# A change to a kernel

A Trainium2 kernel in raw Bass. Each change is traced through the code before it is run; then its result is given, and at the end why.

## The inputs

From the reference program:

~~~python
kernel_name = 'mk_pixart_resid_d2_seqx_r8_7ea5da'
~~~

The reference program's inputs, by name, type and shape:

~~~text
x: float32 [2, 512, 128]
cond_1024: float32 [2, 128]
ctx_1024: float32 [2, 77, 128]
mask_BxS_bf0: bool [2, 512]
mask_BxS2_bf0: bool [2, 77]
L0_xcond_attn1_wq: float32 [128, 1024]
L0_xcond_attn1_wk: float32 [128, 1024]
L0_xcond_attn1_wv: float32 [128, 1024]
L0_xcond_attn1_wo: float32 [1024, 128]
L0_xcond_attn1_bo: float32 [128]
L0_xcond_attn2_wq: float32 [128, 1024]
L0_xcond_attn2_wk: float32 [128, 1024]
L0_xcond_attn2_wv: float32 [128, 1024]
L0_xcond_attn2_wo: float32 [1024, 128]
L0_xcond_attn2_bo: float32 [128]
L0_xcond_ff_w1: float32 [128, 1024]
L0_xcond_ff_b1: float32 [1024]
L0_xcond_ff_w2: float32 [512, 128]
L0_xcond_ff_b2: float32 [128]
L0_xcond_norm1_w: float32 [128, 256]
L0_xcond_norm1_b: float32 [256]
L0_xcond_norm2_w: float32 [128, 256]
L0_xcond_norm2_b: float32 [256]
L0_xcond_norm3_w: float32 [128, 256]
L0_xcond_norm3_b: float32 [256]
L0_ffn_positions: int32 [128]
L0_ffn_theta: float32 [32]
L0_ffn_gamma1: float32 [128]
L0_ffn_gamma2: float32 [128]
L0_ffn_q_w: float32 [128, 1024]
L0_ffn_q_b: float32 [1024]
L0_ffn_k_w: float32 [128, 1024]
L0_ffn_k_b: float32 [1024]
L0_ffn_v_w: float32 [128, 1024]
L0_ffn_v_b: float32 [1024]
L0_ffn_o_w: float32 [1024, 128]
L0_ffn_o_b: float32 [128]
L0_ffn_router_w: float32 [128, 31]
L0_ffn_router_b: float32 [31]
L0_ffn_sh_w1: float32 [128, 128]
L0_ffn_sh_b1: float32 [128]
L0_ffn_sh_w2: float32 [128, 128]
L0_ffn_sh_b2: float32 [128]
L0_ffn_re_w1: float32 [31, 128, 128]
L0_ffn_re_b1: float32 [31, 128]
L0_ffn_re_w2: float32 [31, 128, 128]
L0_ffn_re_b2: float32 [31, 128]
L1_xcond_n1_w: float32 [6, 256, 128]
L1_xcond_n1_b: float32 [6, 256]
L1_xcond_n2_w: float32 [6, 256, 128]
L1_xcond_n2_b: float32 [6, 256]
L1_xcond_n3_w: float32 [6, 256, 128]
L1_xcond_n3_b: float32 [6, 256]
L1_xcond_qkv_w: float32 [6, 384, 128]
L1_xcond_so_w: float32 [6, 128, 128]
L1_xcond_cq_w: float32 [6, 128, 128]
L1_xcond_ck_w: float32 [6, 128, 128]
L1_xcond_cv_w: float32 [6, 128, 128]
L1_xcond_co_w: float32 [6, 128, 128]
L1_xcond_f1_w: float32 [6, 512, 128]
L1_xcond_f1_b: float32 [6, 512]
L1_xcond_f2_w: float32 [6, 128, 512]
L1_xcond_f2_b: float32 [6, 128]
L1_ffn_gate_w: float32 [64, 128]
L1_ffn_gate_bias: float32 [64]
L1_ffn_We_gate: float32 [64, 128, 64]
L1_ffn_We_up: float32 [64, 128, 64]
L1_ffn_We_down: float32 [64, 64, 128]
L1_ffn_Ws_gate: float32 [128, 64]
L1_ffn_Ws_up: float32 [128, 64]
L1_ffn_Ws_down: float32 [64, 128]
~~~

## The kernel

This version passes the check below. Parts that the changes do not touch are left out, as marked.

~~~python
from contextlib import ExitStack
import numpy as np
import concourse.bass as bass
from concourse import mybir
ALU = mybir.AluOpType
ACT = mybir.ActivationFunctionType
AX = mybir.AxisListType
F32 = mybir.dt.float32
BF16 = mybir.dt.bfloat16
I32 = mybir.dt.int32
U8 = mybir.dt.uint8
P = 128
B = 2
S = 512
TB = S // P
T = B * TB
CTX = 77
H = 16
DH = 64
PAIRS = H // 2
LAYERS = 6
HD = 8
# ... lines 23 to 35 left out
PAIR_D = E_D // 2
class Chain:
    def __init__(self, eng, sem):
        self.eng, self.sem, self.base, self.n = eng, sem, 0, 0
# ... lines 40 to 43 left out
    def after(self, ins):
        self.step(ins)
        self.eng.wait_ge(self.sem, self.base + self.n)
# ... lines 47 to 97 left out
    for bank in banks:
        last = pe.matmul(m.ps[:, bank, :], lhsT=m.zero[:, 0:P], rhs=m.zero[:], start=False, stop=True)
# ... lines 100 to 102 left out
def build(nc, a, debug=None):
    ctx = ExitStack()
    with ctx:
# ... lines 106 to 108 left out
        def sem(name):
            taken.append(nc.alloc_semaphore(name=name))
            return taken[-1]
# ... lines 112 to 116 left out
        m.sb, m.sem = sb, sem
# ... lines 118 to 120 left out
        m.hT = sb("hT", [P, B, S])
# ... lines 122 to 127 left out
        m.ident = sb("ident", [P, P])
        m.identb = sb("identb", [P, P], BF16)
        m.zero = sb("zero", [1, S], BF16)
        m.condT = sb("condT", [P, B])
        m.ctxT = sb("ctxT", [P, B, CTX])
# ... lines 133 to 135 left out
        m.ps = ctx.enter_context(nc.psum_tensor("ps", [P, 8, 512], F32))
        m.big = sb("big", [P, E_MOE * EW])
        m.pair = sb("pair", [P, 4 * S])
        m.cn = sb("cn", [P, T * P])
# ... lines 140 to 179 left out
        last = pe.matmul(emb[:, k, :], lhsT=normw[:, k * P:(k + 1) * P], rhs=m.condT[:], start=True, stop=True)
    last.then_inc(done, 1)
class Opening:
# ... lines 183 to 216 left out
        for one in (m.ident, m.identb):
# ... lines 218 to 237 left out
    def copy(self, act, b, bank):
        act.wait_ge(self.outer[b].turned, 1)
        self.outer[b].copy(act, bank).then_inc(self.outer[b].hT_ready, 1)
# ... lines 241 to 254 left out
    def angles(self, dve, part):
        TWO_PI = 6.283185307179586
        C1 = 6.28125
        C2 = float(np.uint32(np.float32(TWO_PI - C1).view(np.uint32) & 0xFFFFF000).view(np.float32))
# ... lines 259 to 299 left out
def norm_block(nc, m, name, k=None, first=None, add_row=None, rms_row=None, to_y=False,
               first_only=False, loads=None, later=None):
    order = m.sem(name + "_order")
    xn_ready, turned, hT_ready = m.sem(name + "_xn"), m.sem(name + "_turned"), m.sem(name + "_hT")
    emb_done, tables = m.sem(name + "_emb"), m.sem(name + "_tables")
    with nc.Block() as block:
# ... lines 306 to 308 left out
        def _(dve):
# ... lines 310 to 313 left out
            source = m.x if first_only else m.y
# ... lines 315 to 334 left out
        def _(act):
# ... lines 336 to 343 left out
            for b in range(B):
# ... lines 345 to 347 left out
                else:
                    act.activation(m.hT[:, b, :], m.ps[:, b, :], ACT.Identity, bias=m.aff[:, k, 1, b:b + 1],
                                   scale=m.aff[:, k, 0, b:b + 1]).then_inc(hT_ready, 1)
class Norm:
# ... lines 352 to 354 left out
        self.order, self.xn_ready, self.turned, self.hT_ready = \
# ... lines 356 to 366 left out
    def root(self, dve, part):
        m, c = self.m, self.c
        if part == 0:
            seed_steps(c, dve, m, TB, self.rms_row is not None)
        else:
            y, t, u, v = m.rs[:, 0:TB], m.lnt[:, 0:TB], m.lnu[:, 0:TB], m.lnv[:, 0:TB]
            c.after(dve.tensor_tensor(t, y, y, ALU.mult))
            c.after(dve.scalar_tensor_tensor(u, t, -0.5, v, ALU.mult, ALU.mult))
            c.after(dve.scalar_tensor_tensor(y, u, 1.5, y, ALU.add, ALU.mult))
# ... lines 376 to 390 left out
    def turn(self, pe, out):
        m, b = self.m, self.b
        pe.wait_ge(self.xn_ready, 1)
        for t in range(TB):
            last = pe.transpose(out[:, t * P:(t + 1) * P], m.xn[:, b * TB + t, :], m.ident[:])
        return last
    def copy(self, act, source):
        m, b, k = self.m, self.b, self.k
        if k is None:
            return act.activation(m.hT[:, b, :], source, ACT.Copy)
        return act.activation(m.hT[:, b, :], source, ACT.Identity, bias=m.aff[:, k, 1, b:b + 1],
                              scale=m.aff[:, k, 0, b:b + 1])
def self_attention_block(nc, m, name, w, w_loaded, rope=None, bias=None, tail=None, opening=None):
    causal = rope is not None
    sem = lambda s: m.sem(f"{name}_{s}")
    roped, q_ready, k_ready = sem("roped"), sem("q_ready"), sem("k_ready")
    s_done, max_done, exp_done, inverted, p_ready = \
        (sem(s) for s in ("s_done", "max_done", "exp_done", "inverted", "p_ready"))
    pv_done, cT_ready = sem("pv_done"), sem("cT_ready")
    ring = Mem()
    ring.filled = {bank: sem(f"filled{bank}") for bank in (4, 5, 7)}
    ring.emptied = {bank: sem(f"emptied{bank}") for bank in (4, 5, 7)}
    filled, emptied, place = ring.filled, ring.emptied, {}
    WQ, WK, WV, WO, WQR, WKR = (P * i for i in range(6))
    N = B * PAIRS
    STEPS = N * TB
    SCALE = 0.125
    S_BANK, PV_BANK, RING = 0, 6, (4, 5, 7)
    keys = lambda t: (t + 1) * P if causal else S
    first_q = lambda kt: kt * P if causal else 0
    half = lambda h: slice(DH * h, DH * (h + 1))
    ps = m.ps
# ... lines 423 to 425 left out
    def turned(i):
# ... lines 427 to 430 left out
    def arrived(eng, key):
        bank, use = place[key]
        eng.wait_ge(filled[bank], use)
        return bank
    def drained(eng, key):
        bank, use = place[key]
        eng.wait_ge(emptied[bank], use)
    ring.arrived, ring.drained = arrived, drained
    with nc.sbuf_tensor(name + "_q", [P, 3, S], F32) as qT, \
            nc.sbuf_tensor(name + "_k", [P, 3, S], F32) as kT, \
            nc.sbuf_tensor(name + "_rot", [P, 2, 2, S], F32) as rot, \
            nc.sbuf_tensor(name + "_v", [P, 4, TB, P], F32) as v, \
            nc.sbuf_tensor(name + "_nm", [P, 2, 2], F32) as nm, \
            nc.sbuf_tensor(name + "_sums", [P, 2, 2], F32) as sums, \
            nc.sbuf_tensor(name + "_inv", [P, 2, 2], F32) as inv, \
            nc.sbuf_tensor(name + "_p", [P, 2, 2, S], F32) as prob, \
            nc.sbuf_tensor(name + "_pT", [P, 2, TB, 2, S], F32) as probT, \
            nc.sbuf_tensor(name + "_cT", [P, 2, S], F32) as cT, nc.Block() as block:
# ... lines 449 to 466 left out
        def _(pe):
            hT = lambda n: m.hT[:, n // PAIRS, :]
            weight = lambda n, col: w[:, n % PAIRS, col:col + P]
            uses, turns, begun = dict.fromkeys(RING, 0), [], []
            def fill(key):
                bank = RING[len(turns) % len(RING)]
                turns.append(key)
                uses[bank] += 1
                place[key] = bank, uses[bank]
                if uses[bank] > 1:
                    pe.wait_ge(emptied[bank], uses[bank] - 1)
                return bank
# ... lines 479 to 515 left out
            def turn(i):
# ... lines 517 to 577 left out
        def _(act):
# ... lines 579 to 584 left out
            def exps(i):
                n, t = divmod(i, TB)
                act.wait_ge(max_done, i + 1)
                if i >= 2:
                    for key, _ in turned(i - 2):
                        arrived(act, key)
                for h in range(2):
                    act.activation(prob[:, i % 2, h, 0:keys(t)], ps[:, S_BANK + 2 * (i % 2) + h, 0:keys(t)], ACT.Exp,
                                   bias=nm[:, i % 2, h:h + 1], accum_out=sums[:, i % 2, h:h + 1]).then_inc(exp_done, 1)
            def copy_turned(i):
                n, t = divmod(i, TB)
                if t == 0 and n >= 2:
                    act.wait_ge(pv_done, (n - 1) * TB)
# ... lines 598 to 603 left out
            def copy_context(n):
                act.wait_ge(pv_done, (n + 1) * TB)
# ... lines 606 to 612 left out
                ins.then_inc(cT_ready, 1)
# ... lines 614 to 619 left out
            for i in range(STEPS):
# ... lines 621 to 628 left out
                if opening is not None and (n, t) == (PAIRS - 4, 3):
                    bank = arrived(act, "turn_norm")
                    opening.outer[1].copy(act, ps[:, bank, :]).then_inc(emptied[bank], 1)
# ... lines 632 to 636 left out
        def _(dve):
# ... lines 638 to 640 left out
            def copy_qk(n, i):
                bank = arrived(dve, ("qk"[i], n))
                if n >= 3:
                    dve.wait_ge(s_done, (n - 2) * TB)
# ... lines 645 to 649 left out
            def rotate(n, i, r):
                bank = arrived(dve, (pieces[2 * i + r], n))
                if n and r == 0:
                    dve.wait_ge((q_ready, k_ready)[i], n)
# ... lines 654 to 657 left out
            def take(n, what):
                if rope is None:
                    copy_qk(n, "qk".index(what))
                else:
                    rotate(n, *divmod(pieces.index(what), 2))
            def row_max(i):
                n, t = divmod(i, TB)
                first = S_BANK + 2 * (i % 2)
                dve.wait_ge(s_done, i + 1)
                dve.tensor_reduce(nm[:, i % 2, :], ps[:, first:first + 2, 0:keys(t)], AX.X, ALU.max, negate=True)\
                    .then_inc(max_done, 1)
            def weights(i):
                n, t = divmod(i, TB)
                dve.wait_ge(exp_done, 2 * (i + 1))
                c.after(dve.reciprocal(inv[:, i % 2, :], sums[:, i % 2, :]))
                for h in range(2):
                    row = prob[:, i % 2, h, 0:keys(t)]
                    dve.tensor_scalar(row, row, inv[:, i % 2, h:h + 1], None, ALU.mult).then_inc(p_ready, 1)
            def add_out(n):
                bank = arrived(dve, ("out", n))
                if n % PAIRS:
                    drained(dve, ("out", n - 1))
                b = n // PAIRS
                y = m.y[:, b * TB:(b + 1) * TB, :]
                dve.tensor_tensor(y, y, ps[:, bank, :].rearrange("p (t d) -> p t d", t=TB), ALU.add)\
                    .then_inc(emptied[bank], 1)
            for what in pieces:
                take(0, what)
            row_max(0)
            row_max(1)
            weights(0)
            for what in pieces:
                take(1, what)
            for i in range(STEPS):
                n, t = divmod(i, TB)
                if n + 2 < N and t in (1, 2):
                    for what in at_step[t - 1]:
                        take(n + 2, what)
                if i + 2 < STEPS:
                    row_max(i + 2)
                if i + 1 < STEPS:
                    weights(i + 1)
                if t == 0 and n >= 3:
                    add_out(n - 3)
                    if n - 3 == PAIRS - 1 and tail is not None:
                        drained(dve, ("out", PAIRS - 1))
                if opening is not None:
                    if (n, t) == (4, 2):
                        drained(dve, ("out", 1))
                    opening.later(dve, n, t)
                if tail is not None:
# ... lines 709 to 965 stand in the diff
        sp.dma_start(w[:, p0:p1, :], source[:, p0:p1, :]).then_inc(loaded, 16)
def stage_a(nc, a, m):
    w1_loaded = [m.sem(f"A1_w_loaded{i}") for i in range(3)]
    w2_loaded = [m.sem(f"A2_w_loaded{i}") for i in range(3)]
    later_loaded = m.sem("later_loaded")
    C4 = 4
    sem = lambda s: m.sem("A3_" + s)
    loaded, g_done, a_done, gelu_done, u_ready, f_done, y_added = \
# ... lines 974 to 980 stand in the diff
            def loads(sp):
                load_pairs(sp, w_self, a["A1_w"], w1_loaded)
                load_pairs(sp, w_cross, a["A2_w"], w2_loaded)
                sp.dma_start(w1[:], a["A_w1"]).then_inc(loaded, 16)
                sp.dma_start(b1[:], a["A_b1"]).then_inc(loaded, 16)
                sp.dma_start(w2[:], a["A_w2"]).then_inc(loaded, 16)
                sp.dma_start(m.normw_later[:], a["norm_w"][:, 3 * 2 * P:21 * 2 * P]).then_inc(later_loaded, 16)
# ... lines 988 to 996 stand in the diff
        if (u, kt) == (PAIRS + 4, 3):
            bank = ring.fill("turn_tail")
            norm.turn(pe, norm.m.ps[:, bank, :]).then_inc(ring.filled[bank], 1)
    def scalar(act, u, kt, ring):
        if (u, kt) == (PAIRS + 4, 3):
            bank = ring.arrived(act, "turn_tail")
            norm.copy(act, norm.m.ps[:, bank, :]).then_inc(ring.emptied[bank], 1)
    def vector(dve, u, kt, ring):
        if (u, kt) == (PAIRS + 2, 1):
            norm.begin(dve)
            norm.stats(dve)
        for part in range(4):
            if (u, kt) == (PAIRS + 2 + (part + 2) // 4, (part + 2) % 4):
                norm.root(dve, part)
        if (u, kt) == (PAIRS + 3, 2):
            norm.apply(dve)
# ... lines 1013 to 1021 stand in the diff
        def _(sp):
# ... lines 1023 to 1031 stand in the diff
                    pe.wait_ge(head.hT_ready, 1)
                for i in range(C4):
                    n = b * C4 + i
                    if n >= 2:
                        pe.wait_ge(gelu_done, n - 1)
                    pe.matmul(m.ps[:, n % 2, :], lhsT=w1[:, (C4 + i) * P:(C4 + i + 1) * P], rhs=m.hT[:, b, :],
                              start=True, stop=True).then_inc(g_done, 1)
                    if n >= 2:
                        pe.wait_ge(u_ready, n - 1)
                    pe.matmul(m.ps[:, 2 + n % 2, :], lhsT=w1[:, i * P:(i + 1) * P], rhs=m.hT[:, b, :],
                              start=True, stop=True).then_inc(a_done, 1)
                if b == 0:
                    head.turn(pe, m.ps[:, 7, :]).then_inc(head.turned, 1)
# ... lines 1045 to 1051 left out
        @block.scalar
        def _(act):
            act.wait_ge(loaded, 48)
            for n in range(B * C4):
                act.wait_ge(g_done, n + 1)
                if n >= 2:
                    act.wait_ge(u_ready, n - 1)
                act.activation(g[:, n % 2, :], m.ps[:, n % 2, :], ACT.Gelu,
                               bias=b1[:, C4 + n % C4:C4 + n % C4 + 1]).then_inc(gelu_done, 1)
                if n == C4 - 1:
                    act.wait_ge(head.turned, 1)
# ... lines 1063 to 1072 stand in the diff
            for b in range(B):
                for i in range(C4):
                    n = b * C4 + i
                    dve.wait_ge(gelu_done, n + 1)
                    dve.wait_ge(a_done, n + 1)
                    dve.scalar_tensor_tensor(u[:, b, i, :], m.ps[:, 2 + n % 2, :], b1[:, i:i + 1], g[:, n % 2, :],
                                             ALU.add, ALU.mult).then_inc(u_ready, 1)
                    if n < 2:
                        head.root(dve, 2 * n)
                        head.root(dve, 2 * n + 1)
                    if n == 2:
                        head.apply(dve)
            c = Chain(dve, y_added)
# ... lines 1086 to 1091 left out
def stage_b(nc, a, m, e):
    w_loaded = m.sem("B_w_loaded")
    wa_loaded = [m.sem(f"B1_w_loaded{i}") for i in range(3)]
    def loads(sp):
        load_pairs(sp, wa, a["B_w"], wa_loaded)
        for i in range(E_MOE // B_CHUNK):
            part = slice(i * B_CHUNK, (i + 1) * B_CHUNK)
            sp.dma_start(e.w[:, part, :], a["B_ew"][part].rearrange("e p c -> p e c")).then_inc(w_loaded, 16)
        sp.dma_start(e.b2, a["B_b2"]).then_inc(w_loaded, 16)
        sp.dma_start(e.rw[:], a["B_rw"]).then_inc(w_loaded, 16)
        sp.dma_start(e.rb[:], a["B_rb"].rearrange("(o e) -> o e", o=1).broadcast_to([P, E_R])).then_inc(w_loaded, 16)
    with nc.sbuf_tensor("B1_w", [P, PAIRS, 6 * P], F32) as wa, \
            nc.sbuf_tensor("B3_small", [P, ROUTER_SMALL], F32) as small:
        norm_block(nc, m, "B0n", first=True, rms_row=R_G1, to_y=True, add_row=R_OB, loads=loads,
                   later=m.normw_later)
        tail = batch0_tail(m, e, Router(m, "B3", e, small, 0), w_loaded)
        self_attention_block(nc, m, "B1", wa, wa_loaded, rope=((m.cosq, m.sinq), (m.cos[:], m.sin[:])), bias=m.bias, tail=tail)
EXPERT_LOADS = E_MOE // B_CHUNK + 3
ROUTER_SMALL = TB * (E_R + 1 + 2 * TOPK_PAD + 8 + 1)
class Router(Norm):
    def __init__(self, m, name, e, small, b):
        super().__init__(m, name, b, rms_row=R_G2)
        self.e = e
        self.logits_done, self.l_ready, self.e_done, self.gates_ready, self.g_turned, self.gT_ready = \
            (m.sem(f"{name}_{s}") for s in ("logits_done", "l_ready", "e_done", "gates_ready", "g_turned", "gT_ready"))
# ... lines 1117 to 1122 left out
        self.nm, self.ssum = part(1), part(1)
# ... lines 1124 to 1130 left out
    def shift(self, dve, source):
        c = self.c
        c.step(dve.memset(self.aff[:, :, E_R:TOPK_PAD], -1.0))
        c.after(dve.tensor_tensor(self.lg, source[:, 0:TB * 32].rearrange("p (t e) -> p t e", e=32)[:, :, 0:E_R],
                                  self.e.rb[:].rearrange("p (o e) -> p o e", o=1).broadcast_to([P, TB, E_R]), ALU.add))
        c.after(dve.tensor_reduce(self.nm[:, :, 0], self.lg, AX.X, ALU.max))
        dve.tensor_tensor(self.lg, self.lg, self.nm.broadcast_to([P, TB, E_R]), ALU.subtract).then_inc(self.l_ready, 1)
    def exps(self, act):
        act.wait_ge(self.l_ready, 1)
        act.activation(self.aff[:, :, 0:E_R], self.lg, ACT.Exp).then_inc(self.e_done, 1)
# ... lines 1141 to 1163 left out
def batch0_tail(m, e, r, w_loaded):
    tail = Mem()
    ps = m.ps
    def tensor(pe, u, kt, ring):
        if (u, kt) == (PAIRS + 4, 3):
            bank = ring.fill("turn_tail")
            r.turn(pe, ps[:, bank, :]).then_inc(ring.filled[bank], 1)
        if (u, kt) == (PAIRS + 5, 1):
            pe.wait_ge(w_loaded, 16 * EXPERT_LOADS)
# ... lines 1173 to 1178 left out
    def scalar(act, u, kt, ring):
        if (u, kt) == (PAIRS + 4, 3):
            bank = ring.arrived(act, "turn_tail")
            r.copy(act, ps[:, bank, :]).then_inc(ring.emptied[bank], 1)
# ... lines 1183 to 1205 left out
    tail.tensor, tail.scalar, tail.vector = tensor, scalar, vector
# ... lines 1207 to 1214 left out
HALF = 64
# ... lines 1216 to 1412 left out
CONSTS_SMALL = 6
CONSTS = CONSTS_SMALL + 2
# ... lines 1415 to 1432 left out
D_STRIDE = 30
# ... lines 1434 to 1436 left out
def experts_plan():
    last = [(UNITS - B + b) * WINDOW + VECTOR[b]["FEED_BACK"][0] for b in range(B)]
    plan = {"PE": [], "ACT": [], "DVE": []}
    begin = 0
    for b in range(B):
# ... lines 1442 to 1450 left out
        for half in range(2):
            plan["DVE"].append((at + 114 + 14 * ROUTE_PARTS + 28 * half, "split_gates", b, half))
        begin = max(begin, at + D_EXPERTS)
        for e in range(STEPS_D + 1):
            place = begin + e * D_STRIDE
# ... lines 1456 to 1509 left out
    d.hT = flat[:, 0:2 * S].rearrange("p (b s) -> p b s", b=B)
# ... lines 1511 to 1559 left out
        nm, nmp = sb("nm", [P, 2, TB, 2, 2]), sb("nmp", [P, 2, TB, 8], BF16)
        nmT = sb("nmT", [8, 2, S], BF16)
        nmx, nmpx = sb("nmx", [P, TB, H]), sb("nmpx", [P, TB, 4, 2, H], BF16)
        nmTx = sb("nmTx", [P, S], BF16)
        prob = m.big[:, 0:8 * S].rearrange("p (i j k s) -> p i j k s", i=2, j=2, k=2)
# ... lines 1565 to 1578 left out
        cn = m.cn[:].rearrange("p (b t d) -> p b t d", b=B, d=P)
        cT = sb("cT", [P, S])
        qx = sb("qx", [P, S])
        rotx = m.hT
        hT = sb("hT", [P, S])
        ps = m.ps
        SCALE = 1.0 / float(np.sqrt(np.float32(HD)))
        S_BANK, ST_BANK, PV_BANK, RING = 0, 2, 4, (5, 6, 7)
# ... lines 1587 to 1601 left out
        w_loaded = (w_loaded0, w_loaded1)
# ... lines 1603 to 1608 left out
        y_added = m.sem("C_y_added")
# ... lines 1610 to 1614 left out
        filled = {0: filled0, 1: filled1, 2: filled2, 3: filled3, 4: filled4, 5: filled5, 6: filled6, 7: filled7}
        emptied = {0: emptied0, 1: emptied1, 2: emptied2, 3: emptied3, 4: emptied4, 5: emptied5, 6: emptied6, 7: emptied7}
        place = {}
        def arrived(eng, key):
            bank, use = place[key]
            eng.wait_ge(filled[bank], use)
            return bank
        def drained(eng, key):
            bank, use = place[key]
            eng.wait_ge(emptied[bank], use)
        layer = lambda n: n // B
        weight = lambda n, col: w[:, layer(n) % 2, col:col + P]
# ... lines 1627 to 1645 left out
                def fill(key):
                    turns.append(key)
                    return take(key, RING[(len(turns) - 1) % len(RING)])
# ... lines 1649 to 1658 left out
                def turn_max(n, q):
                    pe.wait_ge(nm_ready, n * QUADS + q + 1)
                    bank = fill(("nmT", n, q))
                    out = ps[0:8, bank, 0:S // 2].bitcast(BF16)
                    for t in range(TB):
                        last = pe.transpose(out[:, t * P:(t + 1) * P], nmp[:, q % 2, t, :], m.identb[:])
                    last.then_inc(filled[bank], 1)
# ... lines 1666 to 2131 left out
                def exps(n, j, hp):
                    q, kt, pq = tile_T_of(j)
                    g = n * 16 + j // 2
                    if g >= 2:
                        act.wait_ge(pv_done, g - 1)
                    bank = arrived(act, ("st", n, j, hp))
                    act.activation(prob[:, kt % 2, pq, 1 - hp, :], ps[:, bank, :], ACT.Exp, scale=SCALE)\
                        .then_inc(emptied[bank], 1)
# ... lines 2140 to 2142 left out
                def copy_max(n, q):
                    bank = arrived(act, ("nmT", n, q))
                    if n or q >= 2:
                        act.wait_ge(max_stacked, (n * QUADS + q - 1) * 32)
                    act.activation(nmT[:, q % 2, :], ps[0:8, bank, 0:S // 2].bitcast(BF16), ACT.Copy)\
                        .then_inc(emptied[bank], 1)
                def copy_context(c, k):
                    bank = arrived(act, ("cT", c, k))
                    act.activation(cT[:], ps[:, bank, :], ACT.Copy).then_inc(emptied[bank], 1)
# ... lines 2152 to 2297 left out
                def row_max(n, i, hp):
                    q, pq, t = tile_of(i)
                    bank = arrived(dve, ("s", n, i, hp))
                    dve.tensor_reduce(nm[:, q % 2, t, pq, hp:hp + 1], ps[:, bank, :], AX.X, ALU.max,
                                      negate=True).then_inc(emptied[bank], 1)
                def split_max(n, q):
                    drained(dve, ("s", n, 8 * q + 7, 1))
                    if n or q >= 2:
                        k = n * QUADS + q - 2
                        arrived(dve, ("nmT", k // QUADS, k % QUADS))
                    two = nmp[:, q % 2, :, :].rearrange("p t (h w k) -> p w t h k", h=2, w=2)
                    source = nm[:, q % 2, :, :, :].rearrange("p t k h -> p t h k")
                    c_.after(dve.tensor_copy(two[:, 0], source))
                    dve.tensor_tensor(two[:, 1], source, two[:, 0], ALU.subtract).then_inc(nm_ready, 1)
# ... lines 2312 to 2324 left out
                def add_out(c, k):
                    bank = arrived(dve, ("out", c, k))
                    dve.tensor_tensor(tiles(c), tiles(c), ps[:, bank, :].rearrange("p (t d) -> p t d", t=TB), ALU.add)\
                        .then_inc(emptied[bank], 1)
# ... lines 2329 to 2672 left out
    half = DH // 2
# ... lines 2674 to 2677 left out
    w1 = cat([i[f + "re_w1"], i[f + "sh_w1"][None]])
    w2 = cat([i[f + "re_w2"], i[f + "sh_w2"][None]])
    b1 = cat([i[f + "re_b1"], i[f + "sh_b1"][None]])
# ... lines 2681 to 2684 left out
    head, dim = 2 * (row % 8) + row // HALF, row % HALF // 8
    headx = 4 * (row % 32 // HD) + row // 32
    dimx = row % HD
    place, turned = head * HD + dim, head * HD + rolled(dim)
# ... lines 2689 to 2720 left out
~~~

## The check

Each version is built for the chip and then run in the instruction-level simulator with its race detector on. The run must end, and the outputs must be finite and agree with the reference within bounds. A version can fail by a data race, a semaphore race, a deadlock, NaN or inf, wrong values, a read of memory that it has not written, or a refusal by the build. The simulator fills memory that was never written with NaN and refuses most reads of bytes that still belong to an earlier tile.

## Change 1, to the kernel above

~~~diff
--- before.py
+++ after.py
@@ -709,257 +709,239 @@
                     tail.vector(dve, n, t, ring)
             for n in range(N - 3, N):
                 add_out(n)
-def cross_attention_block(nc, m, name, w, w_loaded, out, head, tail):
+def cross_attention_block(nc, m, name, w, w_loaded, head, tail):
     sem = lambda s: m.sem(f"{name}_{s}")
-    ones_zeroed, consts_set = sem("ones_zeroed"), sem("consts_set")
-    kp_done, vp_done, k_ready, v_ready = sem("kp_done"), sem("vp_done"), sem("k_ready"), sem("v_ready")
-    q_done, q_ready, s_done, max_done, split_order = \
-        (sem(s) for s in ("q_done", "q_ready", "s_done", "max_done", "split_order"))
-    nm_ready, nm_turned, nmT_ready = sem("nm_ready"), sem("nm_turned"), sem("nmT_ready")
-    st_done, exp_done, den_done, pv_done, inverted, cn_ready = \
-        (sem(s) for s in ("st_done", "exp_done", "den_done", "pv_done", "inverted", "cn_ready"))
-    out_done, oT_ready, o_turned, y_added = sem("out_done"), sem("oT_ready"), sem("o_turned"), sem("y_added")
-    TAIL_ADDED = 1
+    kp_done, vp_done, zeroed, k_ready, v_ready = \
+        (sem(s) for s in ("kp_done", "vp_done", "zeroed", "k_ready", "v_ready"))
+    s_done, nm_ready, shifted, exp_done, weigh_order, p_ready = \
+        (sem(s) for s in ("s_done", "nm_ready", "shifted", "exp_done", "weigh_order", "p_ready"))
+    p_turned, pT_ready, pv_done, cT_ready = (sem(s) for s in ("p_turned", "pT_ready", "pv_done", "cT_ready"))
+    RING = (4, 5, 6, 7)
+    filled = {bank: sem(f"filled{bank}") for bank in RING}
+    emptied = {bank: sem(f"emptied{bank}") for bank in RING}
+    place = {}
     WQ, WK, WV, WO = (P * i for i in range(4))
     N = B * PAIRS
     SCALE = 0.125
-    S_BANK, ST_BANK, PV_BANK, DEN_BANK, OUT_BANK, MISC = 0, 2, 4, 5, 6, 7
-    CONSTS = 4
+    C2 = 2 * CTX
+    S_BANK, T_BANK = 0, 2
     half = lambda h: slice(DH * h, DH * (h + 1))
     ps = m.ps
+    def arrived(eng, key):
+        bank, use = place[key]
+        eng.wait_ge(filled[bank], use)
+        return bank
+    def drained(eng, key):
+        bank, use = place[key]
+        eng.wait_ge(emptied[bank], use)
     with nc.sbuf_tensor(name + "_q", [P, 3, S], F32) as qT, \
-            nc.sbuf_tensor(name + "_k", [P, PAIRS, B, CTX], F32) as kT, \
+            nc.sbuf_tensor(name + "_k", [P, PAIRS, B, C2], F32) as kT, \
             nc.sbuf_tensor(name + "_v", [CTX, B, PAIRS, P], F32) as v, \
-            nc.sbuf_tensor(name + "_nm", [P, 2, 2, TB], F32) as nm, \
-            nc.sbuf_tensor(name + "_nmp", [P, TB, P], BF16) as nmp, \
-            nc.sbuf_tensor(name + "_nmT", [P, 2, S], BF16) as nmT, \
-            nc.sbuf_tensor(name + "_ones2", [P, CTX], BF16) as ones2, \
-            nc.sbuf_tensor(name + "_ones", [P, DH], F32) as ones, \
-            nc.sbuf_tensor(name + "_p", [CTX, 2, 2, S], F32) as prob, \
-            nc.sbuf_tensor(name + "_den", [P, S], F32) as den, \
-            nc.sbuf_tensor(name + "_cn", [P, 2, S], F32) as cn, \
-            nc.sbuf_tensor(name + "_oT", [P, S], F32) as oT, nc.Block() as block:
+            nc.sbuf_tensor(name + "_nm", [P, 2, 2 * TB], F32) as nm, \
+            nc.sbuf_tensor(name + "_sums", [P, 2 * TB], F32) as sums, \
+            nc.sbuf_tensor(name + "_p", [P, 2, 2 * TB, CTX], F32) as prob, \
+            nc.sbuf_tensor(name + "_pT", [CTX, 2, 2, S], F32) as probT, \
+            nc.sbuf_tensor(name + "_cT", [P, 2, S], F32) as cT, nc.Block() as block:
+        scored = lambda: ps[:, S_BANK:S_BANK + 2, 0:2 * C2].rearrange("p g (c k) -> p g c k", k=CTX)
+        tiles = lambda one: one.rearrange("p (g c) -> p g c", g=2)
         @block.gpsimd
         def _(pool):
-            pool.memset(ones2[:], 0.0).then_inc(ones_zeroed, 1)
-            pool.memset(nmp[:], 0.0).then_inc(consts_set, 1)
-            pool.memset(ones[:], 1.0).then_inc(consts_set, 1)
-            pool.wait_ge(ones_zeroed, 1)
-            pool.wait_ge(consts_set, 2)
-            for h in range(2):
-                pool.memset(ones2[DH * h:DH * h + 2, :], 1.0).then_inc(consts_set, 1)
-                pool.wait_ge(consts_set, 3 + h)
+            pool.memset(kT[DH:P, :, :, 0:CTX], 0.0).then_inc(zeroed, 1)
+            pool.memset(kT[0:DH, :, :, CTX:C2], 0.0).then_inc(zeroed, 1)
         @block.tensor
         def _(pe):
             weight = lambda n, col: w[:, n % PAIRS, col:col + P]
+            uses, turns = dict.fromkeys(RING, 0), []
+            def fill(key):
+                bank = RING[len(turns) % len(RING)]
+                turns.append(key)
+                uses[bank] += 1
+                place[key] = bank, uses[bank]
+                if uses[bank] > 1:
+                    pe.wait_ge(emptied[bank], uses[bank] - 1)
+                return bank
             def queries(n):
-                if n == 0:
-                    pe.wait_ge(v_ready, 2 * B)
-                elif n == 1:
-                    pe.wait_ge(q_ready, 1)
-                else:
-                    pe.wait_ge(nmT_ready, n - 1)
-                pe.matmul(ps[:, MISC, :], lhsT=weight(n, WQ), rhs=m.hT[:, n // PAIRS, :], start=True, stop=True)\
-                    .then_inc(q_done, 1)
+                if n == PAIRS:
+                    drained(pe, "head")
+                bank = fill(("q", n))
+                pe.matmul(ps[:, bank, :], lhsT=weight(n, WQ), rhs=m.hT[:, n // PAIRS, :], start=True, stop=True)\
+                    .then_inc(filled[bank], 1)
             def scores(n):
                 b, p = divmod(n, PAIRS)
-                pe.wait_ge(q_ready, n + 1)
+                drained(pe, ("q", n))
                 if n:
-                    pe.wait_ge(max_done, n)
+                    pe.wait_ge(shifted, n)
+                for t in range(TB):
+                    last = pe.matmul(ps[:, S_BANK + t // 2, t % 2 * C2:(t % 2 + 1) * C2],
+                                     lhsT=qT[:, n % 3, t * P:(t + 1) * P], rhs=kT[:, p, b, :], start=True, stop=True)
+                last.then_inc(s_done, 1)
+            def turn(n):
+                pe.wait_ge(p_ready, n + 1)
+                if n:
+                    pe.wait_ge(pT_ready, n)
                 for t in range(TB):
                     for h in range(2):
-                        last = pe.matmul(ps[:, S_BANK + h, t * CTX:(t + 1) * CTX],
-                                         lhsT=qT[half(h), n % 3, t * P:(t + 1) * P], rhs=kT[half(h), p, b, :],
-                                         start=True, stop=True)
-                last.then_inc(s_done, 1)
-            def turn_max(n):
-                pe.wait_ge(nm_ready, n + 1)
-                pe.wait_ge(q_ready, min(n + 2, N))
-                out = ps[:, MISC, 0:S // 2].bitcast(BF16)
-                for t in range(TB):
-                    last = pe.transpose(out[:, t * P:(t + 1) * P], nmp[:, t, :], m.identb[:])
-                last.then_inc(nm_turned, 1)
-            def scores_T(n):
-                b, p = divmod(n, PAIRS)
-                pe.wait_ge(nmT_ready, n + 1)
-                if n:
-                    pe.wait_ge(exp_done, n)
-                for h in range(2):
-                    pe.matmul(ps[0:CTX, ST_BANK + h, :], lhsT=kT[half(h), p, b, :], rhs=qT[half(h), n % 3, :],
-                              start=True, stop=False)
-                for h in range(2):
-                    last = pe.matmul(ps[0:CTX, ST_BANK + h, :], lhsT=ones2[half(h), :], rhs=nmT[half(h), n % 2, :],
-                                     start=False, stop=True)
-                last.then_inc(st_done, 1)
+                        last = pe.transpose(ps[0:CTX, T_BANK + h, t * P:(t + 1) * P], prob[:, n % 2, 2 * t + h, :],
+                                            m.ident[:])
+                last.then_inc(p_turned, 1)
             def weigh(n):
                 b, p = divmod(n, PAIRS)
-                pe.wait_ge(exp_done, n + 1)
-                if n:
-                    pe.wait_ge(cn_ready, n)
+                pe.wait_ge(pT_ready, n + 1)
+                bank = fill(("c", n))
                 for h in range(2):
-                    last = pe.matmul(ps[half(h), DEN_BANK, :], lhsT=ones[0:CTX, :], rhs=prob[:, n % 2, h, :],
+                    last = pe.matmul(ps[half(h), bank, :], lhsT=v[:, b, p, half(h)], rhs=probT[:, n % 2, h, :],
                                      start=True, stop=True)
-                last.then_inc(den_done, 1)
-                for h in range(2):
-                    last = pe.matmul(ps[half(h), PV_BANK, :], lhsT=v[:, b, p, half(h)], rhs=prob[:, n % 2, h, :],
-                                     start=True, stop=True)
-                last.then_inc(pv_done, 1)
+                last.then_inc(filled[bank], 1)
             def project_out(n):
-                b, p = divmod(n, PAIRS)
-                pe.wait_ge(cn_ready, n + 1)
-                if p == 0:
-                    if b:
-                        pe.wait_ge(y_added, TAIL_ADDED)
-                    else:
-                        pe.wait_ge(head.hT_ready, 1)
-                pe.matmul(ps[:, OUT_BANK, :], lhsT=weight(n, WO), rhs=cn[:, n % 2, :], start=p == 0,
-                          stop=p == PAIRS - 1).then_inc(out_done, 1)
-            def turn_out(source):
+                drained(pe, ("c", n))
+                bank = fill(("out", n))
                 for t in range(TB):
-                    last = pe.transpose(ps[:, OUT_BANK, t * P:(t + 1) * P], source[:, t * P:(t + 1) * P], m.ident[:])
-                last.then_inc(o_turned, 1)
+                    last = pe.matmul(ps[:, bank, t * P:(t + 1) * P], lhsT=cT[:, n % 2, t * P:(t + 1) * P],
+                                     rhs=weight(n, WO), start=True, stop=True)
+                last.then_inc(filled[bank], 1)
             for part in range(3):
                 pe.wait_ge(w_loaded[part], 16)
             for p in range(PAIRS):
-                if p in (2, 4, 6):
-                    pe.wait_ge(k_ready, p // 2)
+                if p in (4, 6):
+                    pe.wait_ge(k_ready, p - 2)
                 last = pe.matmul(ps[:, p // 2 % 2, p % 2 * B * CTX:(p % 2 + 1) * B * CTX], lhsT=weight(p, WK),
                                  rhs=m.ctxT[:], start=True, stop=True)
                 if p % 2:
                     last.then_inc(kp_done, 1)
             for b in range(B):
                 for q in range(2):
-                    pe.matmul(ps[0:CTX, 4 + 2 * b + q, :], lhsT=m.ctxT[:, b, :],
-                              rhs=w[:, 4 * q:4 * q + 4, WV:WV + P], start=True, stop=True).then_inc(vp_done, 1)
+                    bank = fill(("v", b, q))
+                    pe.matmul(ps[0:CTX, bank, :], lhsT=m.ctxT[:, b, :],
+                              rhs=w[:, 4 * q:4 * q + 4, WV:WV + P], start=True, stop=True).then_inc(filled[bank], 1)
             queries(0)
             queries(1)
-            pe.wait_ge(consts_set, CONSTS)
-            pe.wait_ge(k_ready, PAIRS // 2)
+            pe.wait_ge(k_ready, PAIRS)
             scores(0)
-            turn_max(0)
             for u in range(N):
                 if u + 2 < N:
                     queries(u + 2)
                 if u + 1 < N:
                     scores(u + 1)
-                scores_T(u)
                 if u:
                     weigh(u - 1)
-                if u + 1 < N:
-                    turn_max(u + 1)
+                turn(u)
                 if u == 2:
-                    head.turn(pe, ps[:, OUT_BANK, :]).then_inc(head.turned, 1)
-                if u == PAIRS + 2:
-                    pe.wait_ge(oT_ready, 1)
-                    turn_out(oT)
+                    bank = fill("head")
+                    head.turn(pe, ps[:, bank, :]).then_inc(filled[bank], 1)
                 if u >= 2:
                     project_out(u - 2)
-            pe.wait_ge(max_done, N)
-            tail.turn(pe, ps[:, S_BANK, :]).then_inc(tail.turned, 1)
+                if u == N - 1:
+                    bank = fill("tail")
+                    tail.turn(pe, ps[:, bank, :]).then_inc(filled[bank], 1)
             weigh(N - 1)
             project_out(N - 2)
             project_out(N - 1)
         @block.scalar
         def _(act):
             def copy_q(n):
-                act.wait_ge(q_done, n + 1)
-                act.activation(qT[:, n % 3, :], ps[:, MISC, :], ACT.Copy).then_inc(q_ready, 1)
-            def copy_max(n):
-                act.wait_ge(nm_turned, n + 1)
-                act.activation(nmT[:, n % 2, :], ps[:, MISC, 0:S // 2].bitcast(BF16), ACT.Copy).then_inc(nmT_ready, 1)
+                bank = arrived(act, ("q", n))
+                if n >= 3:
+                    act.wait_ge(s_done, n - 2)
+                act.activation(qT[:, n % 3, :], ps[:, bank, :], ACT.Copy, scale=SCALE).then_inc(emptied[bank], 1)
             def exps(n):
-                act.wait_ge(st_done, n + 1)
+                act.wait_ge(shifted, n + 1)
+                act.activation(prob[:, n % 2, :, :], prob[:, n % 2, :, :], ACT.Exp).then_inc(exp_done, 1)
+            def copy_turned(n):
+                act.wait_ge(p_turned, n + 1)
                 if n >= 2:
-                    act.wait_ge(pv_done, n - 1)
-                act.activation(prob[:, n % 2, :, :], ps[0:CTX, ST_BANK:ST_BANK + 2, :], ACT.Exp, scale=SCALE)\
-                    .then_inc(exp_done, 1)
-            def copy_out(b):
-                act.wait_ge(out_done, (b + 1) * PAIRS)
-                act.activation((oT, out)[b][:], ps[:, OUT_BANK, :], ACT.Copy).then_inc(oT_ready, 1)
+                    arrived(act, ("c", n - 2))
+                act.activation(probT[:, n % 2, :, :], ps[0:CTX, T_BANK:T_BANK + 2, :], ACT.Copy).then_inc(pT_ready, 1)
+            def copy_context(n):
+                bank = arrived(act, ("c", n))
+                if n >= 2:
+                    arrived(act, ("out", n - 2))
+                act.activation(cT[:, n % 2, :], ps[:, bank, :], ACT.Copy).then_inc(emptied[bank], 1)
             for b in range(B):
                 for q in range(2):
-                    act.wait_ge(vp_done, 2 * b + q + 1)
-                    act.activation(v[:, b, 4 * q:4 * q + 4, :],
-                                   ps[0:CTX, 4 + 2 * b + q, :].rearrange("p (k d) -> p k d", d=P), ACT.Copy)\
-                        .then_inc(v_ready, 1)
+                    bank = arrived(act, ("v", b, q))
+                    act.activation(v[:, b, 4 * q:4 * q + 4, :], ps[0:CTX, bank, :].rearrange("p (k d) -> p k d", d=P),
+                                   ACT.Copy).then_inc(emptied[bank], 1)
             copy_q(0)
             copy_q(1)
-            copy_max(0)
+            exps(0)
             for u in range(N):
                 if u + 2 < N:
                     copy_q(u + 2)
-                exps(u)
                 if u + 1 < N:
-                    copy_max(u + 1)
+                    exps(u + 1)
+                if u:
+                    copy_context(u - 1)
+                copy_turned(u)
                 if u == 2:
-                    act.wait_ge(head.turned, 1)
-                    head.copy(act, ps[:, OUT_BANK, :]).then_inc(head.hT_ready, 1)
-                if u == PAIRS + 1:
-                    copy_out(0)
-            act.wait_ge(tail.turned, 1)
-            tail.copy(act, ps[:, S_BANK, :]).then_inc(tail.hT_ready, 1)
-            copy_out(1)
+                    bank = arrived(act, "head")
+                    head.copy(act, ps[:, bank, :]).then_inc(emptied[bank], 1)
+                if u == N - 1:
+                    bank = arrived(act, "tail")
+                    tail.copy(act, ps[:, bank, :]).then_inc(emptied[bank], 1)
+            copy_context(N - 1)
         @block.vector
         def _(dve):
-            c = Chain(dve, split_order)
-            def row_max(n):
+            c = Chain(dve, weigh_order)
+            def shift(n):
                 dve.wait_ge(s_done, n + 1)
-                dve.tensor_reduce(nm[:, n % 2, :, :], ps[:, S_BANK:S_BANK + 2, 0:TB * CTX]
-                                  .rearrange("p h (t k) -> p h t k", k=CTX), AX.X, ALU.max, negate=True)\
-                    .then_inc(max_done, 1)
-            def split_max(n):
-                dve.wait_ge(max_done, n + 1)
-                if n:
-                    dve.wait_ge(nm_turned, n)
-                two = nmp[:].rearrange("p t (h c) -> p h t c", h=2)
-                c.after(dve.tensor_copy(two[:, :, :, 0], nm[:, n % 2, :, :]))
-                dve.tensor_tensor(two[:, :, :, 1], nm[:, n % 2, :, :], two[:, :, :, 0], ALU.subtract)\
-                    .then_inc(nm_ready, 1)
-            def normalise(n):
-                dve.wait_ge(den_done, n + 1)
-                dve.reciprocal(den[:], ps[:, DEN_BANK, :]).then_inc(inverted, 1)
-                dve.wait_ge(inverted, n + 1)
-                dve.wait_ge(pv_done, n + 1)
+                dve.tensor_reduce(tiles(nm[:, n % 2, :]), scored(), AX.X, ALU.max).then_inc(nm_ready, 1)
+                dve.wait_ge(nm_ready, n + 1)
                 if n >= 2:
-                    dve.wait_ge(out_done, n - 1)
-                dve.tensor_tensor(cn[:, n % 2, :], ps[:, PV_BANK, :], den[:], ALU.mult).then_inc(cn_ready, 1)
-            def add_out(b, count):
-                dve.wait_ge(o_turned, count)
+                    dve.wait_ge(p_turned, n - 1)
+                dve.tensor_tensor(prob[:, n % 2, :, :].rearrange("p (g c) k -> p g c k", g=2), scored(),
+                                  nm[:, n % 2, :].rearrange("p (g c o) -> p g c o", g=2, o=1)
+                                  .broadcast_to([P, 2, TB, CTX]), ALU.subtract).then_inc(shifted, 1)
+            def weights(n):
+                dve.wait_ge(exp_done, n + 1)
+                c.after(dve.tensor_reduce(sums[:], prob[:, n % 2, :, :], AX.X, ALU.add))
+                c.after(dve.reciprocal(sums[:], sums[:]))
+                dve.tensor_tensor(prob[:, n % 2, :, :], prob[:, n % 2, :, :],
+                                  sums[:].rearrange("p (c o) -> p c o", o=1).broadcast_to([P, 2 * TB, CTX]), ALU.mult)\
+                    .then_inc(p_ready, 1)
+            def add_out(n):
+                bank = arrived(dve, ("out", n))
+                if n % PAIRS:
+                    drained(dve, ("out", n - 1))
+                b = n // PAIRS
                 y = m.y[:, b * TB:(b + 1) * TB, :]
-                dve.tensor_tensor(y, y, ps[:, OUT_BANK, :].rearrange("p (t d) -> p t d", t=TB), ALU.add)\
-                    .then_inc(y_added, 1)
-                dve.wait_ge(y_added, count)
+                dve.tensor_tensor(y, y, ps[:, bank, :].rearrange("p (t d) -> p t d", t=TB), ALU.add)\
+                    .then_inc(emptied[bank], 1)
+            dve.wait_ge(zeroed, 2)
             for i in range(PAIRS // 2):
                 dve.wait_ge(kp_done, i + 1)
-                dve.tensor_copy(kT[:, 2 * i:2 * i + 2, :, :], ps[:, i % 2, 0:2 * B * CTX]
-                                .rearrange("p (k b c) -> p k b c", k=2, b=B)).then_inc(k_ready, 1)
-            dve.wait_ge(consts_set, CONSTS)
+                for h in range(2):
+                    dve.tensor_copy(kT[half(h), 2 * i:2 * i + 2, :, h * CTX:(h + 1) * CTX],
+                                    ps[half(h), i % 2, 0:2 * B * CTX].rearrange("p (k b c) -> p k b c", k=2, b=B))\
+                        .then_inc(k_ready, 1)
             head.begin(dve)
             head.stats(dve)
-            row_max(0)
-            split_max(0)
+            shift(0)
+            weights(0)
             for u in range(N):
                 if u + 1 < N:
-                    row_max(u + 1)
-                    split_max(u + 1)
-                if u:
-                    normalise(u - 1)
+                    shift(u + 1)
+                if u >= 3:
+                    if u == 3:
+                        drained(dve, "head")
+                    add_out(u - 3)
+                if u + 1 < N:
+                    weights(u + 1)
                 if u < 2:
                     head.root(dve, 2 * u)
                     head.root(dve, 2 * u + 1)
                 if u == 1:
                     head.apply(dve)
                 if u == PAIRS + 2:
-                    add_out(0, TAIL_ADDED)
-                if u == PAIRS + 3:
+                    drained(dve, ("out", PAIRS - 1))
                     tail.begin(dve)
                     tail.stats(dve)
-                if u in (PAIRS + 4, PAIRS + 5):
-                    tail.root(dve, 2 * (u - PAIRS - 4))
-                    tail.root(dve, 2 * (u - PAIRS - 4) + 1)
-                if u == PAIRS + 6:
+                if u in (PAIRS + 3, PAIRS + 4):
+                    tail.root(dve, 2 * (u - PAIRS - 3))
+                    tail.root(dve, 2 * (u - PAIRS - 3) + 1)
+                if u == PAIRS + 5:
                     tail.apply(dve)
-            normalise(N - 1)
+            for n in range(N - 3, N):
+                add_out(n)
 W_PARTS = ((0, 1), (1, 4), (4, PAIRS))
 def load_pairs(sp, w, source, w_loaded):
     for (p0, p1), loaded in zip(W_PARTS, w_loaded):
@@ -974,7 +956,7 @@
         (sem(s) for s in ("loaded", "g_done", "a_done", "gelu_done", "u_ready", "f_done", "y_added"))
     norm2 = [Norm(m, f"A2n{b}", b, k=1, add_row=R_BO2) for b in range(B)]
     norm3 = [Norm(m, f"A3n{b}", b, k=2, add_row=R_FB2) for b in range(B)]
-    with nc.sbuf_tensor("A_out", [P, S], F32) as out, nc.sbuf_tensor("A3_w1", [P, 8 * P], F32) as w1, nc.sbuf_tensor("A3_b1", [P, 8], F32) as b1, \
+    with nc.sbuf_tensor("A3_w1", [P, 8 * P], F32) as w1, nc.sbuf_tensor("A3_b1", [P, 8], F32) as b1, \
             nc.sbuf_tensor("A3_w2", [P, C4, P], F32) as w2:
         with nc.sbuf_tensor("A1_w", [P, PAIRS, 4 * P], F32) as w_self, \
                 nc.sbuf_tensor("A2_w", [P, PAIRS, 4 * P], F32) as w_cross:
@@ -988,9 +970,9 @@
                 sp.dma_start(m.bias[:], a["B_bias"]).then_inc(later_loaded, 16)
             self_attention_block(nc, m, "A1", w_self, w1_loaded, tail=norm_tail(norm2[0]),
                                  opening=Opening(m, a, loads))
-            cross_attention_block(nc, m, "A2", w_cross, w2_loaded, out, norm2[1], norm3[0])
+            cross_attention_block(nc, m, "A2", w_cross, w2_loaded, norm2[1], norm3[0])
         feed_forward_a(nc, m, w1, b1, w2, loaded, g_done, a_done, gelu_done, u_ready, f_done, y_added, later_loaded,
-                       out, norm3[1])
+                       norm3[1])
 def norm_tail(norm):
     tail = Mem()
     def tensor(pe, u, kt, ring):
@@ -1013,9 +995,8 @@
     tail.tensor, tail.scalar, tail.vector = tensor, scalar, vector
     return tail
 def feed_forward_a(nc, m, w1, b1, w2, loaded, g_done, a_done, gelu_done, u_ready, f_done, y_added, later_loaded,
-                   out, head):
+                   head):
     C4 = 4
-    o_turned, out_added = m.sem("A3_o_turned"), m.sem("A3_out_added")
     with nc.sbuf_tensor("A3_g", [P, 2, S], F32) as g, nc.sbuf_tensor("A3_u", [P, B, C4, S], F32) as u, \
             nc.Block() as block:
         @block.sync
@@ -1023,9 +1004,6 @@
             sp.wait_ge(later_loaded, 32)
         @block.tensor
         def _(pe):
-            for t in range(TB):
-                last = pe.transpose(m.ps[:, 6, t * P:(t + 1) * P], out[:, t * P:(t + 1) * P], m.ident[:])
-            last.then_inc(o_turned, 1)
             pe.wait_ge(loaded, 48)
             for b in range(B):
                 if b:
@@ -1063,10 +1041,6 @@
                     head.copy(act, m.ps[:, 7, :]).then_inc(head.hT_ready, 1)
         @block.vector
         def _(dve):
-            dve.wait_ge(o_turned, 1)
-            y = m.y[:, TB:2 * TB, :]
-            dve.tensor_tensor(y, y, m.ps[:, 6, :].rearrange("p (t d) -> p t d", t=TB), ALU.add).then_inc(out_added, 1)
-            dve.wait_ge(out_added, 1)
             head.begin(dve)
             head.stats(dve)
             dve.wait_ge(loaded, 48)
~~~

### Trace

1. The hunks in order.
   - Signature and semaphores: `out` goes. `RING = (4, 5, 6, 7)` arrives with `filled`, `emptied` and `place`. S_BANK is 0-1 and T_BANK is 2-3.
   - Tensors: kT widens to [P,8,2,154]. nmp, nmT, ones, ones2, den, cn and oT go. sums, probT and cT arrive, and prob becomes [P,2,8,77].
   - Pool: two memsets into kT, counted on `zeroed`.
   - PE: block-diagonal scores, `turn` of the weights, `weigh` from probT, and a per-pair `project_out` in token-major form.
   - ACT: `scale=SCALE` on the q copy, in-place exps, and copies of probT and cT.
   - DVE: `shift`, `weights`, `add_out`, and new places for the tail parts.
   - stage_a and feed_forward_a: `A_out`, its transpose and its late add go.

2. kT coverage. Pool zeroes `kT[DH:P, :, :, 0:CTX]` and `kT[0:DH, :, :, CTX:C2]`. DVE copies into `kT[half(h), ..., h * CTX:(h + 1) * CTX]`, which is the other two rectangles, so all 154 columns on all 128 partitions are written. DVE does `wait_ge(zeroed, 2)` before it copies. Each i gives two k_ready increments, so four trips give 8. PE does `wait_ge(k_ready, PAIRS)`, which is 8, before scores(0), and this also covers Pool through DVE. Starts at 0 and 64 match between source and destination.

3. K projection banks. p//2%2 gives 0,0,1,1,0,0,1,1. At p=4 the wait is k_ready>=2, both halves of i=0. At p=6 it is 4, both halves of i=1. Bank 1 at p=2 is a first use, and DVE then reads only bank 0. The dropped p=2 wait protected nothing here.

4. Scores. A tile writes bank t//2, columns t%2*154 to +154, so 308 fp32 values fit one 2 KiB bank. Two `start=True` matmuls share a bank. The Trainium skill's page on PSUM says `first_mm` clears bits and not data over the bank; neither tile accumulates afterwards, so t=0's values stay. With K=128 and the zero halves, columns 0:77 are head 0 and 77:154 are head 1. The flat index is g*4 + (t%2)*2 + h = 2t+h, and `turn` reads `prob[:, n % 2, 2 * t + h, :]`, the same order.

5. Do the DVE operands agree? `scored()` is [P,2,4,77]. The reduce output `tiles(nm...)` is [P,2,4]. In the subtract, prob is viewed [P,2,4,77] and nm [P,2,4,1] broadcast: three free dims each, one PSUM input, fp32 throughout. In `weights`, the [P,8,77] reduce goes to [P,8], then a broadcast multiply. Same-engine read-after-write is covered: `wait_ge(nm_ready, n + 1)` after the max, and `c.after` after the sum and the reciprocal.

6. `sums` has one buffer. Can the reduce of weights(1) overwrite it while the multiply of weights(0) reads? That multiply precedes shift(1) in the DVE's FIFO. shift(1) raises shifted to 2, exps(1) waits for it and raises exp_done to 2, and weights(1) waits for that. The same loop holds up to n=15, because shift(n+1) always stands between weights(n) and weights(n+1).

7. prob reuse. shift(n) for n>=2 waits `p_turned, n - 1`, which is turn(n-2) finished. shift(2) waits 1; shift(15) waits 14. exps waits shifted n+1, weights exp_done n+1, turn p_ready n+1: one owner at a time. probT: copy_turned(n) waits for ("c", n-2), the matmuls that last read that slot. T banks: turn(n) waits pT_ready n. S banks: scores(n) waits shifted n, the last read of shift(n-1).

8. Ring, first trips. The v fills take 4,5,6,7 (use 1). q0 takes 4(2) and q1 5(2).
   - u=0: q2 6(2).
   - u=1: q3 7(2), c0 4(3).
   - u=2: q4 5(3), c1 6(3), head 7(3), out0 4(4).
   - u=3: q5 5(4), c2 6(4), out1 7(4).
   - u=4: q6 4(5), which waits emptied4>=4, the add of out0. DVE does that at u=3 after shift(4), which needs scores(4), issued by PE at u=3.

   At DVE u=3, `drained(dve, "head")` needs the ACT copy at u=2. That needs head.apply at DVE u=1 and head.turn at PE u=2. Nothing circles.

9. Ring, middle and end. In steady state q(u+2) follows out(u-4), added at DVE u-1; c(u-1) follows q(u+1); out(u-2) follows c(u-2), already drained.
   - u=13: q15 7, c12 4, out11 5.
   - u=14: c13 on 6 follows out10, added at DVE u=13; out12 on 7 follows q15.
   - u=15: c14 on 4 follows c12; out13 on 5 follows out11, added at DVE u=14; tail on 6 follows c13.
   - After the loop: c15 on 7 follows out12, added at DVE u=15; out14 on 4 follows c14; out15 on 5 follows out13, added in the last DVE loop.

   Every fill has one filled increment and one emptied increment, and the next fill waits for it, so increments from ACT and DVE on one bank cannot swap.

10. ACT order against PE at trip u: copy_q(u+2), exps(u+1), copy_context(u-1), copy_turned(u). PE issues queries(u+2), scores(u+1), weigh(u-1), turn(u). exps(u+1) needs shift(u+1), which needs the scores already issued and, from u=1, turn(u-1) of PE trip u-1. weights(u+1) follows add_out(u-3), whose matmuls are from PE trip u-1. turn(u) needs weights(u) from DVE trip u-1, and u=0 is served by weights(0) before the loop. No cycle appears.

11. qT slots: copy_q(n) from n=3 waits s_done n-2, which is scores(n-3). cT: copy_context(n) waits ("out", n-2). v: PE meets all four v copies through the fills of q0 to q3 before weigh(0).

12. Arithmetic. q carries 0.125, so exp(s - max) needs no scale. `project_out` computes cT.T @ WO, the transpose of the former WO.T @ cn, and adds it token-major. The weights are normalised before PV, which is equivalent.

13. Norms. The head copy writes hT[:,1]; queries(8) at u=6 first drains "head", emptied7>=3. The tail starts at u=10 after add_out(7) and `drained(dve, ("out", PAIRS - 1))`; apply is at u=13 and the turn at PE u=15. The tail copy overwrites hT[:,0], last read by queries(7), and ACT reaches it through filled. The inner lines of begin, stats and apply are left out.

14. Does the next block lack a wait for y of batch 1? `head.begin(dve)` now follows the cross block directly. The passing code's PE there read ACT's `out` with no wait beforehand, and hT still crosses likewise, so the block end must order finished work. The waits on o_turned and out_added left together with their producers. The hidden lines 1045-1051 and 1086-1091 cannot be read for other uses.

15. Space: kT grows by 4928 bytes and probT adds 8192. nmp, nmT, den, oT, `A_out` and the smaller prob return more. Semaphores become fewer.

16. No fault was followed to a failure. The riskiest new access is the refill of ring banks by q(u+2) over out(u-4), closed by `pe.wait_ge(emptied[bank], uses[bank] - 1)` with add_out at DVE trip u-1. Next is the single `sums`, closed by `dve.wait_ge(exp_done, n + 1)`. The forecast is that this version should pass.

Verdict before the run: it passes the check (chance of passing: 89 in 100).

### Result

The version passed the check. It also gave the right result on a Trainium2 chip.

## Why change 1 passed

A near version produced NaN or inf:

~~~text
NonfiniteError: ps has 65536 nan elements, 100%
~~~

From that version to this one:

~~~diff
--- before.py
+++ after.py
@@ -710,5 +710,5 @@
             for n in range(N - 3, N):
                 add_out(n)
-def cross_attention_block(nc, m, name, w, w_loaded, out, head, tail):
+def cross_attention_block(nc, m, name, w, w_loaded, head, tail):
     sem = lambda s: m.sem(f"{name}_{s}")
     kp_done, vp_done, zeroed, k_ready, v_ready = \
@@ -957,5 +957,5 @@
     norm2 = [Norm(m, f"A2n{b}", b, k=1, add_row=R_BO2) for b in range(B)]
     norm3 = [Norm(m, f"A3n{b}", b, k=2, add_row=R_FB2) for b in range(B)]
-    with nc.sbuf_tensor("A_out", [P, S], F32) as out, nc.sbuf_tensor("A3_w1", [P, 8 * P], F32) as w1, nc.sbuf_tensor("A3_b1", [P, 8], F32) as b1, \
+    with nc.sbuf_tensor("A3_w1", [P, 8 * P], F32) as w1, nc.sbuf_tensor("A3_b1", [P, 8], F32) as b1, \
             nc.sbuf_tensor("A3_w2", [P, C4, P], F32) as w2:
         with nc.sbuf_tensor("A1_w", [P, PAIRS, 4 * P], F32) as w_self, \
@@ -971,7 +971,7 @@
             self_attention_block(nc, m, "A1", w_self, w1_loaded, tail=norm_tail(norm2[0]),
                                  opening=Opening(m, a, loads))
-            cross_attention_block(nc, m, "A2", w_cross, w2_loaded, out, norm2[1], norm3[0])
+            cross_attention_block(nc, m, "A2", w_cross, w2_loaded, norm2[1], norm3[0])
         feed_forward_a(nc, m, w1, b1, w2, loaded, g_done, a_done, gelu_done, u_ready, f_done, y_added, later_loaded,
-                       out, norm3[1])
+                       norm3[1])
 def norm_tail(norm):
     tail = Mem()
@@ -996,7 +996,6 @@
     return tail
 def feed_forward_a(nc, m, w1, b1, w2, loaded, g_done, a_done, gelu_done, u_ready, f_done, y_added, later_loaded,
-                   out, head):
+                   head):
     C4 = 4
-    o_turned, out_added = m.sem("A3_o_turned"), m.sem("A3_out_added")
     with nc.sbuf_tensor("A3_g", [P, 2, S], F32) as g, nc.sbuf_tensor("A3_u", [P, B, C4, S], F32) as u, \
             nc.Block() as block:
@@ -1006,7 +1005,4 @@
         @block.tensor
         def _(pe):
-            for t in range(TB):
-                last = pe.transpose(m.ps[:, 6, t * P:(t + 1) * P], out[:, t * P:(t + 1) * P], m.ident[:])
-            last.then_inc(o_turned, 1)
             pe.wait_ge(loaded, 48)
             for b in range(B):
@@ -1046,8 +1042,4 @@
         @block.vector
         def _(dve):
-            dve.wait_ge(o_turned, 1)
-            y = m.y[:, TB:2 * TB, :]
-            dve.tensor_tensor(y, y, m.ps[:, 6, :].rearrange("p (t d) -> p t d", t=TB), ALU.add).then_inc(out_added, 1)
-            dve.wait_ge(out_added, 1)
             head.begin(dve)
             head.stats(dve)
~~~

The change could most easily have broken at the hand-over of `out`. In the old block `copy_out(1)` filled it through `(oT, out)[b][:]`, and the feed-forward block transposed it and added it to y of batch 1. The new cross block never writes `out`. Its own loop `for n in range(N - 3, N): add_out(n)` finishes the y of batch 1 instead. So the reader had to go too: the transposes into `m.ps[:, 6, ...]`, the add into y, and the waits on `o_turned` and `out_added`.

The near version kept `A_out`, the transposes and the add, with no writer left. The message "ps has 65536 nan elements, 100%" fits: 4 transposes of 128 columns on 128 partitions make 128 x 512 = 65536 values, likely all of bank 6. For these transposes the deciding rule is the check's statement that memory never written holds NaN: the message finds it in `ps`, where they put what they read from `out`. On a chip the add would bring stale bytes into y, which is wrong as well (not run).

Inside the new block, `pe.wait_ge(emptied[bank], uses[bank] - 1)` guards ring refills, and each pair's output has its own `add_out`, 16 in all.

The trace in hindsight. The forecast was right. Steps 9, 12 and 14 decide it: every fill has a drain, `project_out` is token-major, and the `out` reader left together with its producer.

Step 15 is false: "return more". Growth per partition is kT 4928, probT 8192 and sums 32, together 13152 bytes. The returns are nmp 1024, nmT 2048, ones2 154, ones 256, den 2048, oT 2048, `A_out` 2048 and prob 3264, together 12890. The block needs 262 bytes more before padding; the build's acceptance settles that it fits.

Steps 13 and 14 rested on left-out lines, and step 14 inferred the block-end ordering; the pass removes that doubt for the simulator, and the chip run gave the right result.

To carry over. When a rewritten block stops producing a buffer that a later block consumes, check that the consumer's read, its add and its waits go in the same change, and that the new block does that work itself.
